# A change to a kernel

A Trainium2 kernel in raw Bass. Each change is traced through the code before it is run; then its result is given, and at the end why.

## The inputs

From the reference program:

~~~python
kernel_name = 'mk_xattn_ffn_d2_seqx_r8_37a8e2'
~~~

The reference program's inputs, by name, type and shape:

~~~text
x: float32 [16, 56, 256]
ctx_1024: float32 [16, 1500, 128]
L0_xattn_Wq: float32 [256, 256]
L0_xattn_bq: float32 [256]
L0_xattn_Wk: float32 [128, 256]
L0_xattn_bk: float32 [256]
L0_xattn_Wv: float32 [128, 256]
L0_xattn_bv: float32 [256]
L0_xattn_Wkv_dca: float32 [128, 512]
L0_xattn_bkv_dca: float32 [512]
L0_xattn_qn_w: float32 [16]
L0_xattn_qn_b: float32 [16]
L0_xattn_kn_w: float32 [16]
L0_xattn_kn_b: float32 [16]
L0_xattn_kn_dca_w: float32 [16]
L0_xattn_kn_dca_b: float32 [16]
L0_xattn_Wo: float32 [256, 256]
L0_xattn_bo: float32 [256]
L0_ffn_input_ids: int32 [4, 128]
L0_ffn_gate_w: float32 [16, 256]
L0_ffn_gate_b: float32 [16]
L0_ffn_W1: float32 [16, 176, 256]
L0_ffn_W3: float32 [16, 176, 256]
L0_ffn_W2: float32 [16, 256, 176]
L0_ffn_Ws1: float32 [176, 256]
L0_ffn_Ws3: float32 [176, 256]
L0_ffn_Ws2: float32 [256, 176]
L1_xattn_Wq: float32 [256, 2048]
L1_xattn_Wk: float32 [128, 2048]
L1_xattn_Wv: float32 [128, 2048]
L1_xattn_Wo: float32 [2048, 256]
L1_xattn_gq: float32 [128]
L1_xattn_gk: float32 [128]
L1_ffn_w_gate: float32 [832, 256]
L1_ffn_w_up: float32 [832, 256]
L1_ffn_w_down: float32 [256, 832]
~~~

## The kernel

This version passes the check below. Parts that the changes do not touch are left out, as marked.

~~~python
from contextlib import ExitStack
import numpy as np
import concourse.bass as bass
from concourse import mybir
F32 = mybir.dt.float32
BF16 = mybir.dt.bfloat16
F32R = mybir.dt.float32r
U32 = mybir.dt.uint32
ALU = mybir.AluOpType
ACT = mybir.ActivationFunctionType
X = mybir.AxisListType.X
P = 128
B, NQ, D = 16, 56, 256
C, H = 128, 16
HQ = H * NQ
HALF = HQ // 2
# ... lines 17 to 20 left out
T = B * NQ
# ... lines 22 to 24 left out
FT = 7
# ... lines 26 to 30 left out
RING = 4
# ... lines 32 to 36 left out
def first_splits(nc, g, ctx):
    sb = lambda n, s, d=F32: ctx.enter_context(nc.sbuf_tensor(f"n_{n}", s, d))
    N = lambda n: g.sem(f"n_{n}")
# ... lines 40 to 81 left out
def phase_keys(nc, g):
    with ExitStack() as ctx:
        sb = lambda n, s, d=F32: ctx.enter_context(nc.sbuf_tensor(f"n_{n}", s, d))
        N = lambda n: g.sem(f"n_{n}")
# ... lines 86 to 191 left out
        def _(pe):
            pe.wait_ge(w_split, 2)
            def step(b, i, pair):
                if held(b):
                    pe.wait_ge(y_split, b + 1)
                def squared_heads(j, s):
                    n, unit = rows1(j), 2 * (NK * b + j) + s
# ... lines 199 to 201 left out
                    for c in range(0, 1024, 512):
                        cols = slice(1024 * s + c, 1024 * s + c + 512)
# ... lines 204 to 231 left out
        def _(act):
# ... lines 233 to 235 left out
            def step(b, i, pair):
                for j in range(NK):
                    def squares(s):
                        n, unit = rows1(j), 2 * (NK * b + j) + s
# ... lines 240 to 275 left out
        def _(dve):
# ... lines 277 to 286 left out
            def step(b, i, pair):
                for j in range(NK):
                    def sums(s):
                        n, unit = rows1(j), 2 * (NK * b + j) + s
# ... lines 291 to 319 left out
def phase_layernorm(nc, g, name):
    with ExitStack() as ctx:
        sb = lambda n, s, d=F32: ctx.enter_context(nc.sbuf_tensor(f"{name}_{n}", s, d))
        st, mv, rs = sb("st", [TT, NT, 6]), sb("mv", [TT, NT, 2]), sb("rs", [TT, NT])
        ps = [ctx.enter_context(nc.psum_tensor(f"{name}_ps{i}", [P, 512], F32)) for i in range(4)]
        stats, xn_ready = g.sem(f"{name}_stats"), g.sem(f"{name}_xn_ready")
        std = [g.sem(f"{name}_std{half}") for half in range(2)]
        tr, copied = g.sem(f"{name}_tr"), g.sem(f"{name}_copied")
# ... lines 328 to 331 left out
        def _(dve):
# ... lines 333 to 340 left out
            for half in range(2):
# ... lines 342 to 344 left out
                for t in range(HT * half, HT * half + HT):
                    dve.tensor_scalar(g.xn[:, t, :], g.x[:, t, :], mv[:, t, 0:1], rs[:, t:t + 1],
                                      ALU.subtract, ALU.mult).then_inc(xn_ready, 1)
            for n in range(0, 4, 2):
                dve.wait_ge(tr, n + 1)
                dve.tensor_copy(g.xnT[:, 0, n // 2 * HALF:(n // 2 + 1) * HALF], ps[n][:, 0:HALF]).then_inc(copied, 1)
        @block.scalar
        def _(act):
# ... lines 353 to 355 left out
            for n in range(1, 4, 2):
                act.wait_ge(tr, n + 1)
                act.activation(g.xnT[:, 1, n // 2 * HALF:(n // 2 + 1) * HALF], ps[n][:, 0:HALF], ACT.Copy).then_inc(copied, 1)
# ... lines 359 to 367 left out
def phase_queries0(nc, g):
    with ExitStack() as ctx:
        sb = lambda n, s, d=F32: ctx.enter_context(nc.sbuf_tensor(f"q0_{n}", s, d))
        S = lambda n: g.sem(f"q0_{n}")
# ... lines 372 to 380 left out
        eps_set, qw_ready, d_psum, high, split, stored = [
# ... lines 382 to 386 left out
        def _(sp):
            sp.dma_start(wqa[:, :, :], g.a["L0_Wq"]).then_inc(in_done, 16)
            sp.dma_start(g.cols[:, :, :], g.a["cols0"]).then_inc(in_done, 16)
            sp.dma_start(dif[:, :], g.a["dif"]).then_inc(in_done, 16)
            load_splits(sp, g)
            for half in range(2):
                sp.wait_ge(split, half + 1)
                for n in range(2 * half, 2 * half + 2):
                    sp.dma_start(g.qcdram[:, :, n, :].rearrange("b p q -> p b q"),
                                 q4[:, n, :].bitcast(F32).rearrange("p (b q) -> p b q", b=B)).then_inc(stored, 16)
            sp.wait_ge(stored, 64)
# ... lines 398 to 423 left out
        def _(act):
            for half in range(2):
                act.wait_ge(c_psum, half + 1)
                act.activation(v2(sq[half]), ps[2 + half][:, :, 0:HALF], ACT.Square).then_inc(sq_ready, 1)
# ... lines 428 to 433 left out
            for half in range(2):
                act.wait_ge(d_psum, half + 1)
                act.activation(v2n(half, 0), ps[2 + half][:, :, 0:HALF], ACT.Copy).then_inc(high, 1)
        @block.vector
        def _(dve):
# ... lines 439 to 444 left out
            for half in range(2):
                dve.wait_ge(sq_ready, half + 1)
                dve.tensor_copy(v2(qc[half]), ps[2 + half][:, :, 0:HALF]).then_inc(c_ready, 1)
# ... lines 448 to 465 left out
def phase_dca(nc, g):
    NKD = B * DCA
    GB = 4
    with ExitStack() as ctx:
        sb = lambda n, s, d=F32: ctx.enter_context(nc.sbuf_tensor(f"d_{n}", s, d))
        S = lambda n: g.sem(f"d_{n}")
# ... lines 472 to 561 left out
        def _(act):
# ... lines 563 to 570 left out
            for n in range(G):
# ... lines 572 to 576 left out
                act.activation(f(pT[n % 2]), pt[:, 0:2 * GB * NQ], ACT.Copy).then_inc(pT_ready, 1)
                act.wait_ge(o_psum, n + 1)
                act.activation(g.od[:, :, n * GB * NQ:(n + 1) * GB * NQ],
                               po[n % 2][:, 0:2 * GB * NQ].rearrange("p (a n) -> p a n", a=2), ACT.Copy).then_inc(o_ready, 1)
# ... lines 581 to 587 left out
        def _(dve):
# ... lines 589 to 612 left out
            for half in range(2):
                dve.tensor_scalar(kT[:, half, :], pt[:, half * NKD:(half + 1) * NKD], g.cols[:, half, 4:5], HD0 ** -0.5,
# ... lines 615 to 623 left out
            def shift(n):
# ... lines 625 to 630 left out
                dve.tensor_tensor(p3(n), s3, along(smax[n % 2][:, :]), ALU.subtract).then_inc(s_ready, 1)
# ... lines 632 to 645 left out
def query_weights(nc, g, ctx):
    sb = lambda n, s, d=F32: ctx.enter_context(nc.sbuf_tensor(f"q1_{n}", s, d))
    g.wq = [sb(f"wq{i}", [P, 2, HC * HD1]) for i in range(2)]
    g.wqh, g.wql = [[sb(f"{n}{i}", [P, 2, HC * HD1], F32R) for i in range(2)] for n in ("wqh", "wql")]
    g.wq_in = [g.sem(f"q1_wq_in{i}") for i in range(2)]
    g.wq_high, g.wq_split = g.sem("q1_wq_high"), g.sem("q1_wq_split")
def load_wq(sp, g, c):
    sp.dma_start(g.wq[c % 2][:, :, :], g.a["L1_Wq"][c]).then_inc(g.wq_in[c % 2], 16)
def split_wq(pool, g, c):
    w, high, low = g.wq[c % 2][:, :, :], g.wqh[c % 2][:, :, :], g.wql[c % 2][:, :, :]
    pool.wait_ge(g.wq_in[c % 2], 16 * (c // 2) + 16)
    pool.tensor_tensor(high, w, g.ones[:, 0:1].unsqueeze(1).broadcast_to([P, 2, HC * HD1]), ALU.mult).then_inc(g.wq_high, 1)
    pool.wait_ge(g.wq_high, c + 1)
    pool.tensor_tensor(low, w, high, ALU.subtract).then_inc(g.wq_split, 1)
# ... lines 660 to 665 stand in the diff
        scale, eps = sb("scale", [P, 3]), sb("eps", [P, 1])
        xh, xl = sb("xh", [P, 2, T], F32R), sb("xl", [P, 2, T], F32R)
        wk = [sb(f"wk{i}", [P, HC, C]) for i in range(2)]
# ... lines 669 to 676 stand in the diff
        po = [ctx.enter_context(nc.psum_tensor(f"q1_po{i}", [P, 512], F32)) for i in range(2)]
        sc_in, wk_in, sc_ready = S("sc_in"), [S("wk_in0"), S("wk_in1")], S("sc_ready")
        x_high, x_split = S("x_high"), S("x_split")
        wk_scaled, wk_high, wk_split = S("wk_scaled"), S("wk_high"), S("wk_split")
# ... lines 681 to 687 stand in the diff
        def piece(u):
            v = u - BACK
            return (v, v // NT, v % NT // 2, v % 2) if v >= 0 else None
# ... lines 691 to 693 left out
        def _(sp):
# ... lines 695 to 702 left out
                load_wq(sp, g, c)
                sp.wait_ge(wk_split, c - 1)
                load_wk(sp, c)
# ... lines 706 to 716 stand in the diff
                if c >= 2:
                    pool.wait_ge(q_psum, NT * (c - 1))
                split_wq(pool, g, c)
            def key_weights_of(c):
                pool.wait_ge(wk_scaled, c + 1)
                if c >= 2:
                    pool.wait_ge(out_psum, NT * (c - 1))
                pool.tensor_tensor(wkh[c % 2][:, :, :], wk[c % 2][:, :, :], g.ones[:, 0:1].unsqueeze(1).broadcast_to([P, HC, C]),
                                   ALU.mult).then_inc(wk_high, 1)
                pool.wait_ge(wk_high, c + 1)
# ... lines 727 to 737 stand in the diff
            query_weights_of(2)
            low_outputs(0)
            query_weights_of(3)
            low_outputs(1)
            key_weights_of(2)
            low_outputs(2)
            low_outputs(3)
            key_weights_of(3)
            for n in range(4, NG):
                low_outputs(n)
        @block.tensor
        def _(pe):
            def project(u):
# ... lines 751 to 757 left out
                cols = slice(t * TT, (t + 1) * TT)
                for k in range(2):
                    high, low = xh[:, k, cols], xl[:, k, cols]
# ... lines 761 to 772 left out
            def back(v, c, h, half):
# ... lines 774 to 776 left out
                if v >= 2:
                    pe.wait_ge(copied, 2 * v - 2)
                high, low = v2(qh[c % 2], half)[:, h, :], v2(ql[c % 2], half)[:, h, :]
                dst = po[v % 2][:, 0:HALF]
                pe.matmul(dst, wkh[c % 2][:, h, :], high, start=True, stop=False)
                pe.matmul(dst, wkh[c % 2][:, h, :], low, start=False, stop=False)
                pe.matmul(dst, wkl[c % 2][:, h, :], high, start=False, stop=True).then_inc(out_psum, 1)
            for u in range(UNITS + BACK):
# ... lines 785 to 788 left out
                if piece(u):
                    back(*piece(u))
        @block.scalar
        def _(act):
            for half in range(2):
                act.activation(v2(xh, half), v2(g.xnT, half), ACT.Copy).then_inc(x_high, 1)
# ... lines 795 to 804 left out
            def high(u):
                c, t = u // NT, u % NT
                act.wait_ge(qT_psum, u + 1)
                if t == 0 and c >= 2:
                    act.wait_ge(out_psum, NT * (c - 1))
                act.activation(qh[c % 2][:, :, t * TT:(t + 1) * TT],
                               tp[u % 2][:, 0:HC * TT].rearrange("p (h n) -> p h n", h=HC), ACT.Copy).then_inc(q_high, 1)
# ... lines 812 to 825 stand in the diff
                if 0 <= u - 1 < UNITS:
                    root(u - 1)
                if u < UNITS:
                    square(u)
                if piece(u):
                    out(*piece(u))
        @block.vector
        def _(dve):
            for half in range(2):
                dve.wait_ge(x_high, half + 1)
                dve.tensor_tensor(v2(xl, half), v2(g.xnT, half), v2(xh, half), ALU.subtract).then_inc(x_split, 1)
# ... lines 837 to 850 left out
            def low(u):
                c, t = u // NT, u % NT
                dve.wait_ge(q_high, u + 1)
                cols = slice(t * TT, (t + 1) * TT)
                dve.tensor_tensor(ql[c % 2][:, :, cols], tp[u % 2][:, 0:HC * TT].rearrange("p (h n) -> p h n", h=HC),
                                  qh[c % 2][:, :, cols], ALU.subtract).then_inc(q_low, 1)
# ... lines 857 to 861 left out
                    dve.wait_ge(sc_ready, 2)
                dve.wait_ge(wk_in[c % 2], 16 * (c // 2) + 16)
                dve.tensor_scalar(wk[c % 2][:, :, :], wk[c % 2][:, :, :], scale[:, 2:3], None, ALU.mult).then_inc(wk_scaled, 1)
# ... lines 865 to 871 stand in the diff
                if 0 <= u - HL < UNITS:
                    low(u - HL)
                if u < UNITS:
                    sums(u)
                if u < UNITS and u % NT == 3:
# ... lines 877 to 882 stand in the diff
    g.y1 = [sb(f"y1{i}", [P, NK, C + 1]) for i in range(2)]
    g.Qh, g.Ql = [sb(f"{n}0", [P, HQ], F32R) for n in ("Qh", "Ql")]
    g.ys_in, g.y1_in = [[g.sem(f"a1_{n}_in{i}") for i in range(2)] for n in ("ys", "y1")]
    g.q_stored = [g.sem(f"q1_stored{i}") for i in range(2)]
def output_weights(nc, g, ctx):
    sb = lambda n, s: ctx.enter_context(nc.sbuf_tensor(f"p1_{n}", s, F32))
    g.S0, g.M = sb("S0", [P, NK, HQ]), sb("M", [P, H, D])
    for m, n in ((g.yh, "yh"), (g.yl, "yl")):
        m.append(ctx.enter_context(nc.sbuf_tensor(f"a1_{n}1", [P, SEQ], F32R)))
# ... lines 892 to 897 stand in the diff
    sp.dma_start(g.y1[i][0:KR1, NK - 1, 0:C],
                 g.a["ctx"][b, (NK - 1) * P:SEQ, :]).then_inc(g.y1_in[i], 16)
# ... lines 900 to 906 left out
def phase_attention1(nc, g):
    rows = lambda j: P if j < NK - 1 else KR1
# ... lines 909 to 920 stand in the diff
        sb = lambda n, s, d=F32: ctx.enter_context(nc.sbuf_tensor(f"a1_{n}", s, d))
        two = lambda n, s, d=F32: [sb(f"{n}{i}", s, d) for i in range(2)]
        yh, yl, y1, ys_in, y1_in = g.yh, g.yl, g.y1, g.ys_in, g.y1_in
        mb2, Qh, Ql = sb("mb2", [P, HQ]), [g.Qh, sb("Qh1", [P, HQ], F32R)], [g.Ql, sb("Ql1", [P, HQ], F32R)]
        S = [g.S0, sb("S1", [P, NK, HQ])]
        mx, mb = two("mx", [P, HQ]), sb("mb", [P, HQ])
        mcol, diag, ones = sb("mcol", [P, FT]), sb("diag", [P, HQ], F32R), sb("ones", [P, P], F32R)
        rden, on, oT = sb("rden", [P, FT]), sb("on", [P, FT, C]), sb("oT", [P, HQ])
        ring = [ctx.enter_context(nc.psum_tensor(f"a1_ring{i}", [P, 512], F32)) for i in range(RING)]
        tb = ctx.enter_context(nc.psum_tensor(f"a1_tb", [P, 512], F32))
        ob = [ctx.enter_context(nc.psum_tensor(f"a1_ob{i}", [P, 512], F32)) for i in range(3)]
        N = lambda n: g.sem(f"a1_{n}")
        one_set = N("one_set")
        s_ready, s_scaled, mx_ready = N("s_ready"), N("s_scaled"), N("mx_ready")
        mT_ready, mT_taken, diag_ready = N("mT_ready"), N("mT_taken"), N("diag_ready")
# ... lines 936 to 942 stand in the diff
        from_ = lambda b, least: not isinstance(b, int) or b >= least
        by_act = lambda unit: sum(2 * j + 1 <= unit for j in ACT_HALF)
# ... lines 945 to 953 left out
        def _(sp):
            def load_next(b, i):
                if from_(b, 2):
                    sp.wait_ge(s_ready, SC * (b - 1))
                load_split(sp, g, b, i)
                sp.dma_start(Qh[i][:, :].bitcast(F32), g.qhdram[b]).then_inc(ys_in[i], 16)
                sp.dma_start(Ql[i][:, :].bitcast(F32), g.qldram[b]).then_inc(ys_in[i], 16)
# ... lines 961 to 963 left out
            for i in range(2):
                sp.wait_ge(g.q_stored[i], 16 * NG)
# ... lines 966 to 974 left out
            refill(B - 2, 0)
            refill(B - 1, 1)
# ... lines 977 to 983 stand in the diff
                def scores(j):
                    n = rows(j)
                    if j == 0:
# ... lines 987 to 1002 stand in the diff
                                pe.wait_ge(s_scaled, SC * b + unit + 1 - (by_act(unit) if first else 0))
                        cols = slice(half * HALF, (half + 1) * HALF)
                        dst = ring[r][0:n, 0:HALF]
                        high, low = yh[i][:, j * P:j * P + n], yl[i][:, j * P:j * P + n]
                        pe.matmul(dst, high, Qh[i][:, cols], start=True, stop=False)
                        pe.matmul(dst, high, Ql[i][:, cols], start=False, stop=False)
                        mm = pe.matmul(dst, low, Qh[i][:, cols], start=False, stop=True)
                        mm.then_inc(s_ready, 1)
                def output(bb, j, k_):
                    n = rows(j)
                    pe.wait_ge(p_ready, NK * bb + j + 1)
                    for k, (lo, hi) in enumerate(OI):
                        for q in range(lo, hi):
                            mm = pe.matmul(ob[k][:, (q - lo) * (C + 1):(q - lo + 1) * (C + 1)],
                                           S[k_][0:n, j, q * P:(q + 1) * P], y1[k_][0:n, j, :],
# ... lines 1018 to 1020 left out
                def maxima(k):
                    if k:
                        pe.wait_ge(mT_taken, 2 * (b - 1) + 1)
                    else:
                        pe.wait_ge(mx_ready, NK * b)
                        if from_(b, 3):
                            pe.wait_ge(oT_copied, 2 * (b - 2))
# ... lines 1028 to 1031 left out
                def spread():
                    if isinstance(b, int) and b == 1:
                        pe.wait_ge(one_set, 3)
# ... lines 1035 to 1042 stand in the diff
                    pe.wait_ge(on_ready, 3 * (b - 1))
                    if k:
                        pe.wait_ge(oT_copied, 2 * (b - 2) + 1)
                    else:
                        pe.wait_ge(mT_taken, 2 * b if back else 2 * B)
                    for q in range(lo, hi):
                        mm = pe.transpose(tb[:, (q - lo) * P:(q - lo + 1) * P], on[:, q, :], g.ident[:, :])
                    mm.then_inc(oT_ready, 1)
                def weights(lo, hi):
                    for m in range(lo, hi):
                        if m == 0:
                            pe.wait_ge(g.wo_in, 16)
                            pe.wait_ge(g.wv_in, 16)
                        if m >= 3:
                            pe.wait_ge(m_copied, m - 2)
                        for k in range(2):
                            mm = pe.matmul(ob[m % 3][:, k * D:(k + 1) * D], g.wv[:, 2 * m + k, :], g.M[:, 2 * m + k, :],
                                           start=True, stop=True)
                        mm.then_inc(m_psum, 1)
                for j in range(NK):
                    if front:
                        scores(j)
                    if isinstance(b, int) and b == 1 and j in WEIGHTS:
                        weights(*WEIGHTS[j])
                    if back and j == 1:
                        maxima(0)
                    if end and j < LAG:
                        for t in ((NK - LAG - 1 + j,) if j < LAG - 1 else (NK - 2, NK - 1)):
# ... lines 1071 to 1077 stand in the diff
                            pe.wait_ge(y1_in[1 - i], 32 * (pair + i))
                            if isinstance(b, int) and b == 1:
                                pe.wait_ge(m_copied, NM)
# ... lines 1081 to 1094 left out
        def _(dve):
            for i in range(2):
                dve.memset(y1[i][:, :, C:C + 1], 1.0).then_inc(one_set, 1)
            def shift(b, k, j, by):
                n = rows(j)
                dve.tensor_tensor(S[k][0:n, j, :], S[k][0:n, j, :], by[0:n, :], ALU.subtract).then_inc(dve_shifted, 1)
# ... lines 1101 to 1116 left out
            def step(b, pair, i, front, nxt, back, end):
# ... lines 1118 to 1120 left out
                for j in range(NK):
                    n = rows(j)
                    if last and j == 2:
                        shift(B - 2, i, DVE_END[1], mb)
                        dve.wait_ge(mb_ready, 2 * B)
# ... lines 1126 to 1128 left out
                    if end and j == LAG:
                        dve.wait_ge(p_used, NK * (b - 1))
                        if from_(b, 3):
                            dve.wait_ge(oT_ready, 2 * (b - 2))
                        normalise(b)
                    if front:
# ... lines 1135 to 1141 stand in the diff
                                S[i][0:n, j, half * HALF:(half + 1) * HALF].rearrange("p (h q) -> p h q", h=8),
                                ring[r][0:n, 0:HALF].rearrange("p (h q) -> p h q", h=8),
                                rk.unsqueeze(2).broadcast_to([n, 8, NQ]), ALU.mult).then_inc(s_scaled, 1)
                    if back and j == 1:
                        reduced(b, 0)
                    if front and j == 1:
                        if first:
                            for k in range(2):
                                dve.wait_ge(g.q_stored[k], 16 * NG)
                            dve.tensor_copy(ones[:, :], g.ones[:, :]).then_inc(one_set, 1)
                        dve.wait_ge(s_scaled, SC * b + 4)
                        dve.tensor_tensor(mx[i][:, :], S[i][:, 0, :], S[i][:, 1, :], ALU.max).then_inc(mx_ready, 2)
                    if back and j == 1:
                        reduced(b, 1)
                    if front and j >= 2:
                        dve.wait_ge(s_scaled, SC * b + 2 * j + 2 - (by_act(2 * j + 1) if first else 0))
# ... lines 1158 to 1160 left out
                        dve.tensor_tensor(mx[i][0:n, :], mx[i][0:n, :], S[i][0:n, j, :], ALU.max).then_inc(mx_ready, 1)
                if first:
                    dve.sem_inc(s_scaled, len(ACT_HALF))
# ... lines 1164 to 1171 left out
        def _(pool):
            def step(b, pair, i, front, nxt, back, end):
                last = isinstance(b, int) and b == B
                for j in range(NK):
                    n = rows(j)
                    if back and not (last and j in DVE_LAST) and not (isinstance(b, int) and b == B - 1 and j in DVE_END):
                        if j == 0 or last and j == 1:
                            pool.wait_ge(mb_ready, 2 * b)
                        pool.tensor_tensor(S[1 - i][0:n, j, :], S[1 - i][0:n, j, :], (mb2 if last else mb)[0:n, :], ALU.subtract)\
# ... lines 1181 to 1188 left out
        @block.scalar
        def _(act):
            def step(b, pair, i, front, nxt, back, end):
# ... lines 1192 to 1198 stand in the diff
                                       ACT.Copy, scale=g.rk[0:n, b, j, 8 + h:9 + h]).then_inc(act_scaled, 1)
                def weights(lo, hi):
                    for m in range(lo, hi):
                        act.wait_ge(m_psum, m + 1)
                        act.activation(g.M[:, 2 * m:2 * m + 2, :].rearrange("p a n -> p (a n)"), ob[m % 3][:, :], ACT.Copy)\
                           .then_inc(m_copied, 1)
                joined = isinstance(b, int) and b == 1
                if isinstance(b, int) and b == 0:
                    for j in ACT_HALF:
# ... lines 1208 to 1213 stand in the diff
                        for q in range(lo, hi):
                            act.activation(diag[:, q * P:(q + 1) * P], g.ident[:, :], ACT.Copy, scale=mcol[:, q:q + 1])\
                               .then_inc(diag_ready, 1)
# ... lines 1217 to 1230 stand in the diff
                        elif last and j in DVE_LAST:
                            act.wait_ge(dve_shifted, len(DVE_END) + DVE_LAST.index(j) + 1)
                        else:
                            act.wait_ge(shifted, NK * (b - 1) + by_pool(j) - (len(DVE_END) if last else 0))
                        act.activation(S[1 - i][0:n, j, :], S[1 - i][0:n, j, :], ACT.Exp).then_inc(p_ready, 1)
                    if end and j in (LAG - 2, LAG - 1):
                        k = j - LAG + 2
                        lo, hi = TI[k]
                        if k == 0 and from_(b, 3):
                            act.wait_ge(stored, 16 * (b - 2))
                        act.wait_ge(oT_ready, 2 * (b - 2) + k + 1)
                        act.activation(oT[:, lo * P:hi * P], tb[:, 0:(hi - lo) * P], ACT.Copy).then_inc(oT_copied, 1)
                        if k:
                            act.wait_ge(oT_copied, 2 * (b - 1))
                            act.dma_start(od[b - 2], oT[:, :]).then_inc(stored, 16)
# ... lines 1246 to 1252 left out
def first_keys(nc, g, ctx):
    sb = lambda n, s: ctx.enter_context(nc.sbuf_tensor(f"a0_{n}", s, F32))
# ... lines 1255 to 1260 left out
    g.c0_in, g.w_in, g.b_in = [g.sem(f"a0_{n}") for n in ("c_in", "w_in", "b_in")]
    g.kT_in, g.v_in, g.qc_in = g.sem("a0_kT_in"), *[[g.sem(f"a0_{n}_in{i}") for i in range(2)] for n in ("v", "qc")]
# ... lines 1263 to 1277 left out
def phase_attention0(nc, g):
    rows = lambda j: P if j < NK - 1 else KR0
# ... lines 1280 to 1284 left out
    with ExitStack() as ctx:
        sb = lambda n, s, d=F32: ctx.enter_context(nc.sbuf_tensor(f"a0_{n}", s, d))
        two = lambda n, s, d=F32: [sb(f"{n}{i}", s, d) for i in range(2)]
        N = lambda n: g.sem(f"a0_{n}")
        kT, qc, v1, octx, kT_in, v_in, qc_in = g.kT, g.qc, g.v1, g.octx, g.kT_in, g.v_in, g.qc_in
        kh, kl = two("kh", [P, 2, SEQ0], F32R), two("kl", [P, 2, SEQ0], F32R)
        QH, QL, QM = [two(n, [P, 2, HALF], F32R) for n in ("QH", "QL", "QM")]
        pr = sb("pr", [P, 4, 2, HALF])
# ... lines 1293 to 1425 left out
        def _(act):
            def high(b, i, chunk):
# ... lines 1428 to 1431 left out
                act.activation(kh[i][:, :, lo:hi], kT[:, :, lo:hi], ACT.Copy).then_inc(k_high, 1)
            def step(p, i, pair):
                for s in range(NK):
                    if held(p):
                        n, t = rows(s), NK * p + s
                        for unit in range(2):
                            act.wait_ge(s_ready, 2 * t + unit + 1)
                            if unit == 0 and later(t - 3):
                                act.wait_ge(p_used, t - 3)
                            act.activation(pr[0:n, s % 4, unit, :], sc[(2 * s + unit) % 3][0:n, 0:HALF], ACT.Exp).then_inc(p_ready, 1)
# ... lines 1442 to 1445 left out
        def _(pool):
            def low(b, i, chunk):
                lo, hi = CHUNKS[chunk]
                pool.wait_ge(k_high, 3 * b + chunk + 1)
                pool.tensor_tensor(kl[i][:, :, lo:hi], kT[:, :, lo:hi], kh[i][:, :, lo:hi], ALU.subtract).then_inc(k_low, 1)
# ... lines 1451 to 1488 left out
        def _(dve):
# ... lines 1490 to 1497 left out
            def step(p, i, pair):
                for s in range(0, NK, 2):
# ... lines 1500 to 1519 left out
                    if s == NK - 2 and held(p + 1):
# ... lines 1521 to 1523 left out
                        for half in range(2):
                            dve.wait_ge(mrow, 2 * b + half + 1)
                            dve.tensor_tensor(QM[1 - i][:, half, :], pre[0][:, half, 0:HALF], QH[1 - i][:, half, :], ALU.add)\
# ... lines 1527 to 1531 left out
def phase_project0(nc, g):
    with ExitStack() as ctx:
        sb = lambda n, s, d=F32: ctx.enter_context(nc.sbuf_tensor(f"p0_{n}", s, d))
        N = lambda n: g.sem(f"p0_{n}")
# ... lines 1536 to 1569 left out
def phase_project1(nc, g):
    with ExitStack() as ctx:
        sb = lambda n, s, d=F32: ctx.enter_context(nc.sbuf_tensor(f"p1_{n}", s, d))
        N = lambda n: g.sem(f"p1_{n}")
# ... lines 1574 to 1576 left out
        ps = [ctx.enter_context(nc.psum_tensor(f"p1_ps{i}", [P, 512], F32)) for i in range(8)]
        ot_in = [g.ot0_in, N("ot_in1")]
        acc_ready, sum_ready, back, added = [N(n) for n in ("acc_ready", "sum_ready", "back", "added")]
# ... lines 1580 to 1585 stand in the diff
        def _(pe):
            for half in range(2):
                pe.wait_ge(ot_in[half], 16)
                for h in range(H):
                    for dk in range(2):
                        mm = pe.matmul(ps[4 + 2 * half + dk][:, 0:HALF].rearrange("p (b q) -> p b q", b=NB),
# ... lines 1592 to 1594 left out
                if half == 0:
                    pe.wait_ge(g.wabs_sums, 3)
                    pe.matmul(ps[0][:, 0:3], g.ones[:, :], g.wabs[:, :], start=True, stop=True).then_inc(g.wsum_psum, 1)
            pe.wait_ge(g.w_steps, 1)
            for m in range(NT // 2):
# ... lines 1600 to 1605 left out
                mm.then_inc(back, 1)
# ... lines 1607 to 1610 left out
        def _(dve):
            sum_ternary(dve, g)
            for half in range(2):
                dve.wait_ge(acc_ready, half + 1)
                for dk in range(2):
                    dve.tensor_copy(sumT[:, dk, half * HALF:(half + 1) * HALF], ps[4 + 2 * half + dk][:, 0:HALF])\
# ... lines 1617 to 1619 left out
            for m in range(NT // 2):
                dve.wait_ge(back, m + 1)
                xs = g.x[:, 2 * m:2 * m + 2, :]
                dve.tensor_tensor(xs, xs, ps[m][0:TT, :].rearrange("p (a n) -> p a n", a=2), ALU.add).then_inc(added, 1)
def phase_moe(nc, g):
    SLOTS = E * CAP
    NOE = 99.0
    with ExitStack() as ctx:
        sb = lambda n, s, d=F32: ctx.enter_context(nc.sbuf_tensor(f"m_{n}", s, d))
        N = lambda n: g.sem(f"m_{n}")
# ... lines 1630 to 1636 left out
        rows = sb("rows", [TT, 2, NT, D + 1])
# ... lines 1638 to 1645 left out
        th = [spare[n][:, T + HALF:T + HALF + FF] for n in range(2)]
        hs, ts = [spare[n][:, 0:T] for n in range(2)], [spare[n][:, T:T + HALF] for n in range(2)]
        yg = rows[:, :, :, 0:D]
# ... lines 1649 to 1655 left out
        side = N("side_steps")
# ... lines 1657 to 1673 left out
        def _(sp):
            def load_w(lo, hi, sem):
                sp.dma_start(w13[:, lo:hi, :, :, :], g.a["W13"][:, lo:hi]).then_inc(sem, 16)
                sp.dma_start(w2a[:, lo:hi, :], g.a["W2a"][:, lo:hi]).then_inc(sem, 16)
                sp.dma_start(w2b[:, lo:hi, :], g.a["W2b"][:, lo:hi]).then_inc(sem, 16)
# ... lines 1679 to 1699 left out
        def _(pool):
            pool.wait_ge(c_in, 16 * 6)
            pool.tensor_copy(rows[:, :, :, D], pair_id[:, :, :]).then_inc(rows_ready, 1)
            pool.tensor_tensor(rows[:, 1, :, 0:D], g.xn[:, :, :], g.ones[0:TT, 0:1].unsqueeze(1).broadcast_to([TT, NT, D]),
# ... lines 1704 to 1707 left out
            for t in range(NT):
                for k in range(2):
                    pool.indirect_dma_start(
                        out=xbuf, out_offset=bass.IndirectOffsetOnAxis(ap=su[:, k * NT + t:k * NT + t + 1], axis=0),
                        in_=rows[:, k, t, :], in_offset=None).then_inc(scattered, 16)
# ... lines 1713 to 1804 left out
        def _(act):
            act.activation(rows[:, 0, :, 0:D], g.xn[:, :, :], ACT.Copy).then_inc(rows_ready, 1)
# ... lines 1807 to 1820 left out
            def step(n, pair, i):
# ... lines 1822 to 1827 left out
                if at_stage(n, 2):
# ... lines 1829 to 1832 left out
                    act.activation(heT[i][:, 0, :], bH[i][:, 0:P], ACT.Copy).then_inc(hT_ready, 1)
                    act.activation(heT[i][0:FB, 1, :], bH[i][0:FB, P:2 * P], ACT.Copy).then_inc(hT_ready, 1)
                if at_stage(n, 3):
# ... lines 1836 to 1839 left out
                    act.activation(ye[1 - i][:, :], bY[1 - i][:, 0:D], ACT.Copy, scale=0.5).then_inc(y_ready, 1)
# ... lines 1841 to 1848 left out
        def _(dve):
# ... lines 1850 to 1867 left out
            dve.reciprocal(a3(sk), a3(dd)).then_inc(side, 1)
            dve.tensor_scalar(a3(tmp), a3(up), 1.0, None, ALU.is_equal).then_inc(side, 1)
            dve.wait_ge(act_steps, 2)
            dve.wait_ge(side, 2)
# ... lines 1872 to 1878 left out
            for k in range(2):
# ... lines 1880 to 1883 left out
                if k == 0:
                    step(dve.tensor_tensor(a3(oh[0]), be(eid[:, :]), bt(ei[:, 0, :]), ALU.is_equal))
                    dve.scalar_tensor_tensor(out=a3(sk), in0=a3(oh[0]), scalar=-3e38, in1=a3(sk), op0=ALU.mult,
                                             op1=ALU.add).then_inc(side, 1)
                    dve.wait_ge(side, 3)
                else:
                    dve.tensor_tensor(a3(oh[1]), be(eid[:, :]), bt(ei[:, 1, :]), ALU.is_equal).then_inc(side, 1)
                    dve.wait_ge(side, 4)
                    step(dve.tensor_tensor(a3(A), a3(oh[0]), a3(oh[1]), ALU.add))
            for k in range(2):
                dve.tensor_tensor(a3(tmp if k else up), a3(oh[k]), a3(sc), ALU.mult).then_inc(side, 1)
                dve.wait_ge(side, 5 + 2 * k)
                dve.tensor_reduce(w[:, k, :], a3(tmp if k else up), X, ALU.add).then_inc(side, 1)
            dve.wait_ge(side, 8)
# ... lines 1898 to 1901 left out
            for k in range(2):
                dve.tensor_tensor(a3(tmp if k else up), a3(oh[k]), a3(pos), ALU.mult).then_inc(side, 1)
                dve.wait_ge(side, 9 + 2 * k)
                dve.tensor_reduce(ps_[:, k, :], a3(tmp if k else up), X, ALU.add).then_inc(side, 1)
            dve.wait_ge(side, 12)
# ... lines 1907 to 1909 left out
            dve.tensor_tensor(a3(sidx), a3(sidx), a3(trash), ALU.subtract).then_inc(side, 1)
            dve.wait_ge(side, 13)
# ... lines 1912 to 1914 left out
            dve.tensor_tensor(a3(w), a3(w), a3(valid), ALU.mult).then_inc(side, 1)
            dve.wait_ge(side, 14)
            dve.tensor_tensor(a3(w), a3(w), den[:, :].unsqueeze(1).broadcast_to([TT, 2, NT]), ALU.mult).then_inc(side, 1)
# ... lines 1918 to 1965 left out
    sb = lambda n, s, d=F32: ctx.enter_context(nc.sbuf_tensor(f"b_{n}", s, d))
# ... lines 1967 to 1996 left out
def phase_bitlinear(nc, g):
    with ExitStack() as ctx:
        sb = lambda n, s, d=F32: ctx.enter_context(nc.sbuf_tensor(f"b_{n}", s, d))
        N = lambda n: g.sem(f"b_{n}")
# ... lines 2001 to 2013 left out
        gu_psum, tanh_ready, h_steps, hT_psum, hT_ready, d_psum, added, stored = [
# ... lines 2015 to 2174 left out
def build(nc, a, out):
    with ExitStack() as ctx:
        sb = lambda n, s, d=F32: ctx.enter_context(nc.sbuf_tensor(n, s, d))
        g = Shared()
        g.a, g.out = a, out
        g.sem = nc.alloc_semaphore
        g.x = sb("x", [TT, NT, D])
        g.rk = sb("rk", [P, B, NK, H])
        g.ident, g.ones = sb("ident", [P, P]), sb("ones", [P, P])
# ... lines 2184 to 2187 left out
        g.qhdram, g.qldram, g.odram = [nc.dram_tensor(f"{n}dram", [B, P, HQ], F32).ap() for n in ("qh", "ql", "o")]
# ... lines 2189 to 2204 left out
                    nc.sbuf_tensor("cols", [P, 2, 5], F32) as g.cols:
# ... lines 2206 to 2227 left out
def laid_out(i):
    rows = lambda w: w.reshape(2, P, -1).transpose(1, 0, 2)
# ... lines 2230 to 2237 left out
    cols = np.stack([np.stack([bq[s], rep(i["L0_xattn_qn_w"]), rep(i["L0_xattn_qn_b"]),
# ... lines 2239 to 2300 left out
~~~

## The check

Each version is built for the chip and then run in the instruction-level simulator with its race detector on. The run must end, and the outputs must be finite and agree with the reference within bounds. A version can fail by a data race, a semaphore race, a deadlock, NaN or inf, wrong values, a read of memory that it has not written, or a refusal by the build. The simulator fills memory that was never written with NaN and refuses most reads of bytes that still belong to an earlier tile.

## Change 1, to the kernel above

~~~diff
--- before.py
+++ after.py
@@ -660,6 +660,8 @@
 def phase_queries1(nc, g):
     UNITS = NC * NT
     TR, HL, BACK = 2, 3, NT + 3
+    STORED = [0, 1, 0, 1, 0, 1, 1, 0]
+    SHARED = 5
     with ExitStack() as ctx:
         sb = lambda n, s, d=F32: ctx.enter_context(nc.sbuf_tensor(f"q1_{n}", s, d))
         S = lambda n: g.sem(f"q1_{n}")
@@ -669,8 +671,11 @@
         wkh, wkl = [[sb(f"{n}{i}", [P, HC, C], F32R) for i in range(2)] for n in ("wkh", "wkl")]
         qh, ql = [[sb(f"{n}{i}", [P, HC, T], F32R) for i in range(2)] for n in ("qh", "ql")]
         sq, ss = [sb(f"sq{i}", [TT, HC * HD1]) for i in range(2)], sb("ss", [TT, 4, HC])
-        qo = [sb(f"qo{i}", [P, B, 2 * NQ]) for i in range(2)]
-        qe = [sb(f"qe{i}", [P, B, 2 * NQ], F32R) for i in range(2)]
+        by_batch = lambda t: t.rearrange("p k n -> p (k n)").rearrange("p (b q) -> p b q", b=B)
+        qo = [sb(f"qo{i}", [P, B, 2 * NQ])[:, :, :] for i in range(2)] + [by_batch(g.xnT[:, :, :])]
+        qe = [sb(f"qe{i}", [P, B, 2 * NQ], F32R)[:, :, :] for i in range(2)] + [by_batch(xh[:, :, :])]
+        place = [0, 1, 0, 1, 0, 1, 2, 0]
+        batches = lambda half: slice(B // 2 * half, B // 2 * (half + 1))
         qn = [g.xn[:, 2 * k:2 * k + 2, :].rearrange("p a n -> p (a n)") for k in range(4)]
         pq = [ctx.enter_context(nc.psum_tensor(f"q1_pq{i}", [P, 512], F32)) for i in range(4)]
         tp = [ctx.enter_context(nc.psum_tensor(f"q1_tp{i}", [P, 512], F32)) for i in range(2)]
@@ -681,7 +686,8 @@
         q_psum, squared, summed, rooted, inverted, q_normed = [
             S(n) for n in ("q_psum", "squared", "summed", "rooted", "inverted", "q_normed")]
         qT_psum, q_high, q_low = S("qT_psum"), S("q_high"), S("q_low")
-        out_psum, copied, q0_high, q0_split, lowered = S("out_psum"), S("copied"), S("q0_high"), S("q0_split"), S("lowered")
+        out_psum, copied, q0_high, q0_split = S("out_psum"), S("copied"), S("q0_high"), S("q0_split")
+        lowered, dve_lowered = [S("lowered0"), S("lowered1")], S("dve_lowered")
         block = ctx.enter_context(nc.Block())
         v2 = lambda t, half: t[:, :, half * HALF:(half + 1) * HALF]
         by_head = lambda t: t.rearrange("p (h d) -> p h d", h=HC)
@@ -706,11 +712,15 @@
             for n in range(NG):
                 cols = slice(2 * NQ * n, 2 * NQ * (n + 1))
                 sp.wait_ge(copied, 8 * n + 8)
-                sp.dma_start(g.qhdram[:, :, cols].rearrange("b c n -> c b n"), qe[n % 2][:, :, :].bitcast(F32))\
-                    .then_inc(g.q_stored[n % 2], 16)
-                sp.wait_ge(lowered, 2 * n + 2)
-                sp.dma_start(g.qldram[:, :, cols].rearrange("b c n -> c b n"), qo[n % 2][:, :, :])\
-                    .then_inc(g.q_stored[n % 2], 16)
+                sp.dma_start(g.qhdram[:, :, cols].rearrange("b c n -> c b n"), qe[place[n]].bitcast(F32))\
+                    .then_inc(g.q_stored[STORED[n]], 16)
+                sp.wait_ge(lowered[0], n + 1)
+                if n < SHARED:
+                    sp.wait_ge(lowered[1], n + 1)
+                else:
+                    sp.wait_ge(dve_lowered, n - SHARED + 1)
+                sp.dma_start(g.qldram[:, :, cols].rearrange("b c n -> c b n"), qo[place[n]])\
+                    .then_inc(g.q_stored[STORED[n]], 16)
         @block.gpsimd
         def _(pool):
             def query_weights_of(c):
@@ -727,11 +737,10 @@
                 pool.tensor_tensor(wkl[c % 2][:, :, :], wk[c % 2][:, :, :], wkh[c % 2][:, :, :], ALU.subtract).then_inc(wk_split, 1)
             def low_outputs(n):
                 pool.wait_ge(q0_split, n + 1)
-                for half in range(2):
-                    batches = slice(B // 2 * half, B // 2 * (half + 1))
+                for half in range(1 if n >= SHARED else 2):
                     pool.wait_ge(copied, 8 * n + 6 + 2 * half)
-                    pool.tensor_tensor(qo[n % 2][:, batches, :].bitcast(F32R), qo[n % 2][:, batches, :], qe[n % 2][:, batches, :],
-                                       ALU.subtract).then_inc(lowered, 1)
+                    pool.tensor_tensor(qo[place[n]][:, batches(half), :].bitcast(F32R), qo[place[n]][:, batches(half), :],
+                                       qe[place[n]][:, batches(half), :], ALU.subtract).then_inc(lowered[half], 1)
             key_weights_of(0)
             query_weights_of(1)
             key_weights_of(1)
@@ -812,14 +821,14 @@
             def out(v, c, h, half):
                 n, side = v // 4, h % 2
                 act.wait_ge(out_psum, v + 1)
-                if v % 4 == 0 and n >= 2:
-                    act.wait_ge(g.q_stored[n % 2], 32 * (n // 2))
+                if v % 4 == 0 and n >= 2 and place[n] < 2:
+                    act.wait_ge(g.q_stored[place[n]], 32 * place[:n].count(place[n]))
                 for t in (qo, qe):
-                    act.activation(t[n % 2][:, 8 * half:8 * half + 8, side * NQ:(side + 1) * NQ],
+                    act.activation(t[place[n]][:, 8 * half:8 * half + 8, side * NQ:(side + 1) * NQ],
                                    po[v % 2][:, 0:HALF].rearrange("p (b q) -> p b q", q=NQ), ACT.Copy).then_inc(copied, 1)
                 if v % 4 == 2:
                     act.wait_ge(copied, 2 * v + 1)
-                    act.activation(g.Qh[:, 2 * NQ * n:2 * NQ * (n + 1)], qo[n % 2][:, 0, :], ACT.Copy).then_inc(q0_high, 1)
+                    act.activation(g.Qh[:, 2 * NQ * n:2 * NQ * (n + 1)], qo[place[n]][:, 0, :], ACT.Copy).then_inc(q0_high, 1)
             for u in range(UNITS + BACK):
                 if 0 <= u - HL < UNITS:
                     high(u - HL)
@@ -865,7 +874,11 @@
             def first_low(n):
                 dve.wait_ge(q0_high, n + 1)
                 cols = slice(2 * NQ * n, 2 * NQ * (n + 1))
-                dve.tensor_tensor(g.Ql[:, cols], qo[n % 2][:, 0, :], g.Qh[:, cols], ALU.subtract).then_inc(q0_split, 1)
+                dve.tensor_tensor(g.Ql[:, cols], qo[place[n]][:, 0, :], g.Qh[:, cols], ALU.subtract).then_inc(q0_split, 1)
+            def low_outputs(n):
+                dve.wait_ge(copied, 8 * n + 8)
+                dve.tensor_tensor(qo[place[n]][:, batches(1), :].bitcast(F32R), qo[place[n]][:, batches(1), :],
+                                  qe[place[n]][:, batches(1), :], ALU.subtract).then_inc(dve_lowered, 1)
             for u in range(UNITS + BACK):
                 if 0 <= u - 1 < UNITS:
                     normalise(u - 1)
@@ -877,6 +890,8 @@
                     scale_keys(u // NT)
                 if piece(u) and piece(u)[0] % 4 == 2:
                     first_low(piece(u)[0] // 4)
+                if piece(u) and piece(u)[0] % 4 == 3 and piece(u)[0] // 4 >= SHARED:
+                    low_outputs(piece(u)[0] // 4)
 def first_context(nc, g, ctx):
     sb = lambda n, s, d=F32: ctx.enter_context(nc.sbuf_tensor(f"a1_{n}", s, d))
     g.yh, g.yl = [[sb(f"{n}0", [P, SEQ], F32R)] for n in ("yh", "yl")]
@@ -892,6 +907,7 @@
     g.wv = sb("wv", [P, H, C])
     g.ot0 = g.S0[:, 0:B // 2, :]
     g.wo_in, g.wv_in, g.ot0_in = g.sem("p1_wo_in"), g.sem("p1_wv_in"), g.sem("p1_ot0_in")
+    g.o_stored = g.sem("p1_o_stored")
 def load_rows(sp, g, b, i):
     sp.dma_start(g.y1[i][:, 0:NK - 1, 0:C],
                  g.a["ctx"][b, 0:(NK - 1) * P, :].rearrange("(j p) c -> p j c", p=P)).then_inc(g.y1_in[i], 16)
@@ -909,12 +925,15 @@
     LAG = 5
     SC = 2 * NK
     USES = SC + 2
+    SPREAD = 3
+    SLOT = 2 * SPREAD + 2
+    slot_of = lambda unit: unit + (2 if unit >= SLOT else 0)
     OI = [(0, 3), (3, 6), (6, 7)]
     TI = [(0, 4), (4, 7)]
     DVE_END = (10, 11)
     DVE_LAST = (0, 2, 3, 5, 7, 8, 10)
     NM = H // 2
-    WEIGHTS = {0: (0, 2), 3: (2, 4), 4: (4, 6), 5: (6, NM)}
+    WEIGHTS = {0: (0, 2), 2: (2, 4), 4: (4, 6), 5: (6, NM)}
     ACT_HALF = range(2, NK, 2)
     od = g.odram
     with ExitStack() as ctx:
@@ -936,7 +955,7 @@
         mb_psum, mb_ready, shifted = N("mb_psum"), N("mb_ready"), N("shifted")
         p_ready, p_used = N("p_ready"), N("p_used")
         rden_ready, on_ready = N("rden_ready"), N("on_ready")
-        oT_ready, oT_copied, stored = N("oT_ready"), N("oT_copied"), N("stored")
+        oT_ready, oT_copied, stored = N("oT_ready"), N("oT_copied"), g.o_stored
         dve_shifted = N("dve_shifted")
         m_psum, m_copied, act_scaled = N("m_psum"), N("m_copied"), N("act_scaled")
         block = ctx.enter_context(nc.Block())
@@ -977,7 +996,6 @@
             sp.wait_ge(p_used, NK * (B - 1))
             sp.wait_ge(stored, 16 * (B // 2))
             sp.dma_start(g.ot0, od[0:B // 2].rearrange("b c n -> c b n")).then_inc(g.ot0_in, 16)
-            sp.wait_ge(stored, 16 * B)
         @block.tensor
         def _(pe):
             def step(b, pair, i, front, nxt, back, end):
@@ -987,16 +1005,16 @@
                         pe.wait_ge(ys_in[i], 64 * pair + (64 if i else 32))
                     first = isinstance(b, int) and b == 0
                     for half in range(2):
-                        use = 2 * j + half + (2 if j >= 3 else 0)
+                        use = slot_of(2 * j + half)
                         r = (USES * i + use) % RING
                         if use < 4:
                             if from_(b, 1):
                                 pe.wait_ge(s_scaled, SC * b - 3 + use)
-                        elif use in (10, 11):
+                        elif use in (SLOT + 4, SLOT + 5):
                             if from_(b, 1):
-                                pe.wait_ge(mb_ready, 2 * (b - 1) + use - 9)
+                                pe.wait_ge(mb_ready, 2 * (b - 1) + use - SLOT - 3)
                         else:
-                            unit = use - 4 if use < 10 else use - 6
+                            unit = use - 4 if use < SLOT + 4 else use - 6
                             if first and unit % 2 and unit // 2 in ACT_HALF:
                                 pe.wait_ge(act_scaled, 8 * (ACT_HALF.index(unit // 2) + 1))
                             else:
@@ -1035,8 +1053,8 @@
                     for half in range(2):
                         pe.wait_ge(diag_ready, FT * b - (0 if half else FT - TI[0][1]))
                         if front:
-                            pe.wait_ge(s_scaled, SC * b + half + 3)
-                        pe.matmul(ring[(USES * i + 6 + half) % RING][:, 0:HALF], ones[:, :],
+                            pe.wait_ge(s_scaled, SC * b + SLOT - 4 + half + 1)
+                        pe.matmul(ring[(USES * i + SLOT + half) % RING][:, 0:HALF], ones[:, :],
                                   diag[:, half * HALF:(half + 1) * HALF], start=True, stop=True).then_inc(mb_psum, 1)
                 def transposes_out(k):
                     lo, hi = TI[k]
@@ -1071,7 +1089,7 @@
                             output(b - 2, t, i)
                     if back and j == 1:
                         maxima(1)
-                    if back and j == 2:
+                    if back and j == SPREAD:
                         spread()
                     if back and j > LAG:
                         if j == LAG + 1:
@@ -1135,7 +1153,7 @@
                         if from_(b, 2):
                             dve.wait_ge(p_used, NK * (b - 2) + j + 1)
                         for half in range(1 if first and j in ACT_HALF else 2):
-                            r = (USES * i + 2 * j + half + (2 if j >= 3 else 0)) % RING
+                            r = (USES * i + slot_of(2 * j + half)) % RING
                             dve.wait_ge(s_ready, SC * b + 2 * j + half + 1)
                             rk = g.rk[0:n, b, j, 8 * half:8 * half + 8]
                             dve.tensor_tensor(
@@ -1192,7 +1210,7 @@
                 ended, last = (isinstance(b, int) and b == v for v in (B - 1, B))
                 by_pool = lambda j: j + 1 - sum(k <= j for k in (DVE_LAST if last else DVE_END if ended else ()))
                 def scaled(j):
-                    n, r = rows(j), (2 * j + 1 + (2 if j >= 3 else 0)) % RING
+                    n, r = rows(j), slot_of(2 * j + 1) % RING
                     act.wait_ge(s_ready, 2 * j + 2)
                     for h in range(8):
                         act.activation(S[i][0:n, j, HALF + h * NQ:HALF + (h + 1) * NQ], ring[r][0:n, h * NQ:(h + 1) * NQ],
@@ -1208,6 +1226,7 @@
                         scaled(j)
                 if joined:
                     weights(*WEIGHTS[0])
+                    weights(*WEIGHTS[2])
                 if back:
                     for k, (lo, hi) in enumerate(TI):
                         act.wait_ge(mT_taken, 2 * (b - 1) + k + 1)
@@ -1217,14 +1236,14 @@
                     if from_(b, 2) and not last:
                         act.wait_ge(shifted, NK * (b - 1))
                     for half in range(2):
-                        r = (USES * i + 6 + half) % RING
+                        r = (USES * i + SLOT + half) % RING
                         act.wait_ge(mb_psum, 2 * (b - 1) + half + 1)
                         act.activation((mb2 if last else mb)[:, half * HALF:(half + 1) * HALF], ring[r][:, 0:HALF], ACT.Copy)\
                            .then_inc(mb_ready, 1)
                 for j in range(NK):
                     n = rows(j)
-                    if joined and j + 3 in WEIGHTS:
-                        weights(*WEIGHTS[j + 3])
+                    if joined and j in (0, 1):
+                        weights(*WEIGHTS[j + 4])
                     if back:
                         if ended and j in DVE_END:
                             act.wait_ge(dve_shifted, DVE_END.index(j) + 1)
@@ -1580,6 +1599,7 @@
         block = ctx.enter_context(nc.Block())
         @block.sync
         def _(sp):
+            sp.wait_ge(g.o_stored, 16 * B)
             sp.dma_start(ot[1][:, :, :], g.odram[NB:B].rearrange("b c n -> c b n")).then_inc(ot_in[1], 16)
             load_ternary(sp, g)
         @block.tensor
~~~

### Trace

1. Hunks, in order.
 - `STORED`, `SHARED` and `place` are added. `qo` and `qe` become lists of three APs, the third over `g.xnT` and `xh`.
 - `lowered` becomes two semaphores, and `dve_lowered` is added.
 - SP stores index by `place` and count on `g.q_stored[STORED[n]]`.
 - Pool lowers only half 0 from group 5 on. ACT `out` and DVE `first_low` re-index, and DVE `low_outputs` takes half 1.
 - `g.o_stored` replaces the phase's `stored`. Its final wait moves from attention1 to project1's SP.
 - The `spread` slots move from uses 6,7 to 8,9, and `spread()` moves from j=2 to j=3. PE, DVE and ACT ring formulas follow.
 - `WEIGHTS` key 3 becomes 2. ACT copies pairs 0..3 up front, then the others at j=0 and 1.

2. Sizes. T and HQ are both 16*56=896 and 2*NQ=112, so there are 8 groups. `v` runs 0..31, consistent with eight t per chunk and four chunks, so UNITS=32 and BACK=11. `by_batch` turns [P,2,896] into 1792 = 16*112 elements in one contiguous row, the same shape as [P,B,112]. The dtypes match the old pair (F32 and F32R), and both are SBUF operands at partition 0.

3. Store counts. `STORED` gives index 0 to n=0,2,4,7 and index 1 to n=1,3,5,6: four groups of two DMAs each, 128 = 16*NG on both. ACT waits at n=2,3 for 32, at n=4,5 for 64, and at n=7 for 32*3=96 on index 0, exactly n=0,2,4. Can n=6 fill a wait early? It counts on index 1, whose last ACT wait (n=5, 64) precedes ACT's writes of group 5. Group 6 is stored later, so no partial count can be mixed.

4. Third place. Group 6 is v=24..27, u=35..38. Who still reads `xh`? PE `project` ends at u=31. `act.wait_ge(out_psum, v + 1)` needs `back(24)`, which PE issues later, and the Trainium skill's TensorE page says matmuls complete in program order. The DVE reads of `g.xnT` and `xh` increment `x_split`; the PE wait on it is among lines not shown, but the matmuls reading `xl` need it. That orders the ACT writes.

5. Lowering. For n=5, Pool waits `q0_split` 6 and `copied` 46, then increments `lowered[0]` to 6. DVE waits `copied` 48 and makes `dve_lowered` 1, and SP waits for 6 and 5-5+1=1. For n=7 the values are 8 and 3. For n=0..4 `lowered[1]` reaches n+1. Batch 0 lies in half 0, which only Pool overwrites, after `first_low`. The DVE half is batches 8..15, disjoint from Pool's.

6. Could DVE stall on it? The first call is at u=34, after `low(31)` in the same trip. It needs ACT `out(23)`, hence PE `back(23)`, whose inputs exist by then. For n=7 ACT waits for group 4's store, which needs Pool, SP and only earlier work of the other engines. No cycle shows.

7. After the phase, group 6's DMA may still read `xh`. Who may reuse those bytes? The allocation sequence in `build` is left out. If `g.S0` starts where `wq` stood, the 24 KiB of wq tensors precede `xh`, putting it no earlier than S0 row 6. DVE passes `dve.wait_ge(g.q_stored[k], 16 * NG)` at j=1 before those rows. ACT's j=6 half needs ring slots that DVE frees after that wait. This placement cannot be proved from printed lines, but they show no unguarded overlap.

8. Ring numbering. `slot_of` sends units 0..7 to 0..7 and 8 onward to 10 onward. Scores(3) takes 6,7, spread takes 8,9 and scores(4) takes 10,11. Spread frees units 4,5 by `SC * b + 5 + half`, correct. Uses 10,11 wait units 6,7. Uses 12,13 wait `mb_ready` 2(b-1)+1 and +2. Use 14 waits unit 8. USES is even, so the slots of a pair of steps close mod 4.

9. Step b=0 has no spread. Use 13 (unit 11) then lands in the bank of use 5 (unit 5), which ACT reads in `scaled(2)`, and `elif use in (SLOT + 4, SLOT + 5)` waits for nothing at b=0. Is the ACT read ordered? No PE wait names `act_scaled` 8. Use 11 waits `s_scaled` 8-1=7, the DVE increment for unit 7. DVE reaches j=3 only after its j=2 maximum, which reads all of `S[i][0:n, j, :]` including ACT's half. Lines 1158 to 1160, before that maximum, are left out. The passing version needs ACT's completion ordered before this very read, and the diff leaves it alone. With that order, ACT unit 5 precedes DVE unit 7, which precedes PE use 11 and then use 13. Use 12's unit 4 is covered by the same count.

10. ACT at b=0: `scaled(4)` reads slot_of(9)=11, bank 3, matching PE. Use 15 waits unit 9 with `act_scaled` 16, ACT_HALF index 1.

11. Joined step b=1. ACT first waits `m_psum` 4, which PE gives at j=2. PE m=3 waits `m_copied` 1, available after ACT's first copy. Diagonals then run, and PE spreads at j=3. PE at j=4 does m=4,5 needing 2 and 3; ACT's j=0 copies them. Scores(5) waits `mb_ready` 2, produced before ACT's loop. PE m=7 waits 5, met by ACT j=0. The later `m_copied, NM` is met after ACT j=1.

12. General and last steps. Before spread, PE j≤3 waits on outputs t up to NK-LAG-1+3 of b-2, whose exps belong to ACT's step b-1. In the last step DVE issues `shift(B-2, i, DVE_END[1], mb)` before waiting `mb_ready` 2B, so ACT finishes step B-1 and makes the diagonals. Spread then has `diag_ready`. Its banks held earlier scores that the maxima feeding the diagonals already consumed. No deadlock.

13. Moved store wait. `sp.wait_ge(g.o_stored, 16 * B)` precedes the only read of `odram[NB:B]`. `ot0` keeps its wait of 16*(B//2), and ACT's reuse wait keeps one store in flight. Could project1 overwrite `oT` early? `oT` is the last SBUF tensor of attention1, above mb2, Qh1, Ql1 and the large S1. DVE's `sumT` and a 28 KiB `ot[1]` need about 35 KiB, below it if the bases match. The other allocations are left out. `load_ternary` follows the wait.

14. Weighing. No certain fault appears. The riskiest new access is PE use 13 at b=0 over ACT's unit 5, closed through the `s_scaled` 7 wait and DVE's ordered maximum. Next are the reuse of `xh` and `oT` across phase ends. The forecast is a pass, with a data race as the leftover risk.

Verdict before the run: it passes the check (chance of passing: 80 in 100).

### Result

The version passed the check. It also gave the right result on a Trainium2 chip.

## Why change 1 passed

A near version failed with a semaphore race:

~~~text
SemaphoreRace: DVE (I-15071) increments semaphore 180:q1_lowered1 from 5 to 6 and is not ordered after SP (I-13746)'s wait for it >= 5, which can be met by Pool (I-13820) (incremented it to 5) and also by this update: on hardware the wait may pass after either.
~~~

From that version to this one:

~~~diff
--- before.py
+++ after.py
@@ -688,5 +688,5 @@
         qT_psum, q_high, q_low = S("qT_psum"), S("q_high"), S("q_low")
         out_psum, copied, q0_high, q0_split = S("out_psum"), S("copied"), S("q0_high"), S("q0_split")
-        lowered = [S("lowered0"), S("lowered1")]
+        lowered, dve_lowered = [S("lowered0"), S("lowered1")], S("dve_lowered")
         block = ctx.enter_context(nc.Block())
         v2 = lambda t, half: t[:, :, half * HALF:(half + 1) * HALF]
@@ -716,5 +716,8 @@
                     .then_inc(g.q_stored[STORED[n]], 16)
                 sp.wait_ge(lowered[0], n + 1)
-                sp.wait_ge(lowered[1], n + 1)
+                if n < SHARED:
+                    sp.wait_ge(lowered[1], n + 1)
+                else:
+                    sp.wait_ge(dve_lowered, n - SHARED + 1)
                 sp.dma_start(g.qldram[:, :, cols].rearrange("b c n -> c b n"), qo[place[n]])\
                     .then_inc(g.q_stored[STORED[n]], 16)
@@ -876,5 +879,5 @@
                 dve.wait_ge(copied, 8 * n + 8)
                 dve.tensor_tensor(qo[place[n]][:, batches(1), :].bitcast(F32R), qo[place[n]][:, batches(1), :],
-                                  qe[place[n]][:, batches(1), :], ALU.subtract).then_inc(lowered[1], 1)
+                                  qe[place[n]][:, batches(1), :], ALU.subtract).then_inc(dve_lowered, 1)
             for u in range(UNITS + BACK):
                 if 0 <= u - 1 < UNITS:
~~~

The risk the near run exposes is the handover of the lowering from one engine to two. For groups 0 to 4 Pool lowers both halves; from `SHARED = 5` on, DVE lowers `batches(1)`. SP must learn that each group's two halves are done before it stores `qo[place[n]]`.

In the near version both engines incremented `lowered[1]`. The message says that SP's wait for >= 5 can be met by Pool's increment to 5 "and also by this update", DVE's. The code shows why. DVE's call for group 5 waits only for `copied` 48. ACT's group 5 waits for the stores of groups 1 and 3, not for group 4. So nothing orders DVE's increment after Pool's fifth or after SP's wait. In the other order (not run), the count could reach 5 with half 1 of group 4 still being lowered, and SP could store it early.

The passing version gives each semaphore one incrementing engine: `lowered[0]` and `lowered[1]` Pool, `dve_lowered` DVE. SP picks by `if n < SHARED`: `lowered[1]` to 5 for group 4, then `dve_lowered` 1, 2, 3 for groups 5, 6, 7. The rule behind the message: an increment that a wait does not count, but that could meet it in place of a counted one, must be ordered after that wait or after the increments that the wait counted. The chip run was also right.

The trace in hindsight. The forecast was right. Step 5 came nearest: it recounted `lowered[0]`, `lowered[1]` and `dve_lowered`, and the counts hold (6 and 1 for group 5, 8 and 3 for group 7). It did not ask whether DVE's increments could meet a wait meant for Pool's, which is what the separate name prevents. The last step ranked the ring bank at use 13 as riskiest instead. Step 9 rests on left-out lines before the j=2 maximum, step 7 on an assumed placement of `g.S0`, and step 13 on unseen allocations. The simulator's pass reports no fault for those on the built program; the unseen lines themselves stay unread.

To carry over. When part of one engine's work moves to a second engine, check that each semaphore the consumer waits on cannot reach its value through the other engine's unordered increment; equal totals do not show that.
